# A change to a kernel

A Trainium2 kernel in raw Bass. Each change is traced through the code before it is run; then its result is given, and at the end why.

## The inputs

From the reference program:

~~~python
kernel_name = 'mk_vit_tower_cls_d4_tok_img768_r4_e8e918'
~~~

The reference program's inputs, by name, type and shape:

~~~text
x: float32 [16, 128, 192, 1]
cls_tok: float32 [1, 1, 192]
L0_tok_dw_w: float32 [192, 1, 7, 1]
L0_tok_pw_w: float32 [192, 192]
L0_tok_pw_b: float32 [192]
L0_tok_ln_g: float32 [192]
L0_tok_ln_b: float32 [192]
L0_attn_qkv_w: float32 [576, 192]
L0_attn_proj_w: float32 [192, 192]
L0_attn_proj_b: float32 [192]
L0_ffn_gate_w: float32 [192, 16]
L0_ffn_gate_b: float32 [16]
L0_ffn_bias: float32 [16]
L0_ffn_Wu: float32 [16, 192, 128]
L0_ffn_bu: float32 [16, 128]
L0_ffn_Wg: float32 [16, 192, 128]
L0_ffn_bg: float32 [16, 128]
L0_ffn_Wd: float32 [16, 128, 192]
L0_ffn_bd: float32 [16, 192]
L0_ffn_sWu: float32 [192, 128]
L0_ffn_sbu: float32 [128]
L0_ffn_sWg: float32 [192, 128]
L0_ffn_sbg: float32 [128]
L0_ffn_sWd: float32 [128, 192]
L0_ffn_sbd: float32 [192]
L1_attn_f_in_w: float32 [768, 192]
L1_attn_f_conv_w: float32 [384, 4]
L1_attn_f_conv_b: float32 [384]
L1_attn_f_xproj_w: float32 [44, 384]
L1_attn_f_dt_w: float32 [384, 12]
L1_attn_f_dt_b: float32 [384]
L1_attn_f_A_log: float32 [384, 16]
L1_attn_f_D_skip: float32 [384]
L1_attn_f_out_w: float32 [192, 384]
L1_attn_b_in_w: float32 [768, 192]
L1_attn_b_conv_w: float32 [384, 4]
L1_attn_b_conv_b: float32 [384]
L1_attn_b_xproj_w: float32 [44, 384]
L1_attn_b_dt_w: float32 [384, 12]
L1_attn_b_dt_b: float32 [384]
L1_attn_b_A_log: float32 [384, 16]
L1_attn_b_D_skip: float32 [384]
L1_attn_b_out_w: float32 [192, 384]
L1_attn_ln_g: float32 [192]
L1_attn_ln_b: float32 [192]
L1_ffn_w1: float32 [768, 192]
L1_ffn_b1: float32 [768]
L1_ffn_alpha_w1: float32 [768]
L1_ffn_alpha_a1: float32 [192]
L1_ffn_w2: float32 [192, 768]
L1_ffn_b2: float32 [192]
L1_ffn_alpha_w2: float32 [192]
L1_ffn_alpha_a2: float32 [768]
L2_attn_W_qkv: float32 [192, 576]
L2_attn_b_qkv: float32 [576]
L2_attn_W_proj: float32 [192, 192]
L2_attn_b_proj: float32 [192]
L2_attn_W_gp: float32 [192, 49]
L2_attn_alpha: float32 [1]
L2_ffn_router_w: float32 [192, 8]
L2_ffn_w_gate: float32 [8, 192, 192]
L2_ffn_w_up: float32 [8, 192, 192]
L2_ffn_w_down: float32 [8, 192, 192]
L2_ffn_ws_gate: float32 [192, 768]
L2_ffn_ws_up: float32 [192, 768]
L2_ffn_ws_down: float32 [768, 192]
L2_ffn_sg_w: float32 [192, 1]
L2_ffn_sg_b: float32 [1]
L3_attn_Wq: float32 [192, 192]
L3_attn_Wk: float32 [192, 192]
L3_attn_Wv: float32 [192, 192]
L3_attn_bv: float32 [192]
L3_attn_Wmix: float32 [12, 192]
L3_attn_Wcb: float32 [12, 192]
L3_attn_Wproj: float32 [192, 192]
L3_attn_bproj: float32 [192]
L3_ffn_router_w: float32 [8, 192]
L3_ffn_w1: float32 [8, 192, 768]
L3_ffn_w2: float32 [8, 768, 192]
~~~

## The kernel

This version passes the check below. Parts that the changes do not touch are left out, as marked.

~~~python
from contextlib import ExitStack, contextmanager
import concourse.bass as bass
from concourse import mybir
ALU = mybir.AluOpType
ACT = mybir.ActivationFunctionType
AX = mybir.AxisListType
F32 = mybir.dt.float32
BF16 = mybir.dt.bfloat16
ds = bass.ds
ITEMS = 16
PATCHES = 128
N = PATCHES + 1
D = 192
HALF = D // 2
# ... lines 15 to 18 left out
RT = 86
# ... lines 20 to 26 left out
    def sb(self, name, shape, dt=F32):
        return self.ctx.enter_context(self.nc.sbuf_tensor(f"{self.name}_{name}", shape, dt))
    def ps(self, name, shape, dt=F32):
        return self.ctx.enter_context(self.nc.psum_tensor(f"{self.name}_{name}", shape, dt))
# ... lines 31 to 52 left out
def layer_norm(nc, dram, h, xn, name, prefetch=None, epsilon=1e-5):
    PER = TILE // RT
    with Stage(nc, name) as st:
        averager = st.sb("averager", [HALF, HALF])
        ident = st.sb("ident", [RT, RT])
# ... lines 58 to 68 left out
        consts = st.sem("consts")
# ... lines 70 to 79 left out
        def cols(t):
            return slice(t * TILE, (t + 1) * TILE)
        with st.block() as block:
# ... lines 83 to 154 left out
            def _(dve):
# ... lines 156 to 163 left out
                def scale(t):
# ... lines 165 to 181 left out
PAIR = 2
# ... lines 183 to 187 left out
def embed_tokens(nc, dram, h, xn):
    TAPS = 7
    PAD = TAPS // 2
    G = 2
    COLS = G * PATCHES
    STEPS = ITEMS // G
    with Stage(nc, "embed") as st:
        x = st.sb("x", [HALF, 2, ITEMS, PATCHES + 2 * PAD])
        empty = st.sb("empty", [BLK, 1, ROW])
        taps = st.sb("taps", [HALF, 2, TAPS])
        diag = st.sb("diag", [HALF, 2, TAPS, HALF])
# ... lines 199 to 201 left out
        cols = st.sb("cols", [HALF, 4, 2])
# ... lines 203 to 211 left out
        y_ps = st.ps("y_ps", [HALF, 2, COLS])
# ... lines 213 to 217 left out
        consts = st.sem("consts")
# ... lines 219 to 240 left out
        with st.block() as block:
# ... lines 242 to 307 left out
            def _(act):
# ... lines 309 to 313 left out
                def copy_y(s):
                    act.wait_ge(y_done, s + 1)
                    for m in range(2):
                        act.activation(y[:, m, :], y_ps[:, m, :], ACT.Identity,
                                       bias=cols[:, 0, m:m + 1]).then_inc(y_ready, 1)
                copy_conv(0)
                copy_y(0)
                def step(s, first, last):
# ... lines 322 to 332 left out
                    for m in range(2):
                        act.activation(h_items[:, m, ds(s * G, G), 1:N],
                                       normed[:, m, :].rearrange("p (b n) -> p b n", b=G), ACT.Relu,
                                       bias=cols[:, 2, m:m + 1], scale=cols[:, 1, m:m + 1]).then_inc(h_ready, 1)
# ... lines 337 to 361 left out
def linear_attention(nc, dram, h, xn):
    HEAD = 16
    SCALE = HEAD ** -0.5
# ... lines 365 to 524 left out
ROW = D + 2
# ... lines 526 to 534 left out
def route(nc, dram, h, xn, name, E, k, extra, choose, prefetch, prefetched, x_tok, pos, pick, home, epsilon=1e-5):
    W = E + extra
    NB = slots_of(E, k)
    with Stage(nc, name + "_route") as st:
        w = st.sb("w", [HALF, 2, W])
        ident = st.sb("ident", [BLK, BLK])
# ... lines 541 to 551 left out
        before = st.sb("before", [BLK, TC, E, E], BF16)
# ... lines 553 to 573 left out
        consts = st.sem("consts")
# ... lines 575 to 590 left out
        with st.block() as block:
# ... lines 592 to 600 left out
            def _(pool):
# ... lines 602 to 605 left out
                pool.memset(ones[:], 1.0).then_inc(consts, 1)
                pool.wait_ge(consts, 4)
                pool.affine_select(out=above[:], in_=ones[:], compare_op=ALU.is_ge, fill=0.0, base=-1,
                                   pattern=[[1, BLK]], channel_multiplier=-1).then_inc(consts, 1)
                pool.memset(valid[:, 0:TC - 1], 1.0).then_inc(consts, 1)
                pool.memset(valid[:, TC - 1:], 0.0).then_inc(consts, 1)
                pool.memset(keep[:], 1.0).then_inc(consts, 1)
                pool.wait_ge(consts, 8)
                pool.memset(valid[0:TAIL, TC - 1:], 1.0).then_inc(consts, 1)
                pool.memset(keep[:, :, 0:1], 0.0).then_inc(consts, 1)
                pool.iota(block_no[:], pattern=[[1, NB]], base=0, channel_multiplier=0,
                          allow_small_or_imprecise_dtypes=True).then_inc(consts, 1)
            @block.tensor
            def _(pe):
# ... lines 620 to 657 left out
                pe.wait_ge(consts, 5)
                pe.wait_ge(taken_ready, 1)
                flat = [t[:].rearrange("p e c -> p (e c)") for t in (taken16, earlier16)]
# ... lines 661 to 665 left out
            def _(act):
                def roots(g):
# ... lines 668 to 670 left out
                    act.activation(std[0:n, c0:c0 + cn], mv[0:n, c0:c0 + cn, 1], ACT.Sqrt,
                                   bias=eps[0:n]).then_inc(std_ready, 1)
                def evacuate(g):
                    c0, cn = TGROUPS[g]
                    n = chunk_rows(c0)
                    for ch in range(c0, c0 + cn):
                        act.wait_ge(xt_done, ch + 1)
                        act.activation(xn[:, :, chunk_cols(ch)],
                                       xt_ps[:, ch % 2, 0:2 * BLK].rearrange("p (m n) -> p m n", m=2)[:, :, 0:n],
                                       ACT.Copy).then_inc(xn_ready, 1)
# ... lines 681 to 685 left out
                act.wait_ge(consts, 2)
# ... lines 687 to 693 left out
                act.activation(f["exps"][:], f["logits"][:], ACT.Exp).then_inc(exp_ready, 1)
            @block.vector
            def _(dve):
                count = [0]
                def link(ins):
                    count[0] += 1
                    ins.then_inc(chain, 1)
# ... lines 701 to 703 left out
                def last(ap, n):
# ... lines 705 to 727 left out
                def normalise(g):
# ... lines 729 to 733 left out
                    for i in range(cn):
                        ins = dve.tensor_scalar(x_tok[0:n, c0 + i, 0, 0:D], ht(g, i, n), mv[0:n, c0 + i, 0:1],
                                                rstd[0:n, c0 + i:c0 + i + 1], ALU.subtract, ALU.mult)
                    ins.then_inc(normed, 1)
# ... lines 738 to 743 left out
                dve.wait_ge(consts, 11)
# ... lines 745 to 812 left out
def shared_mlp(nc, xn, name, units, bias, y, y_scale, w_full, w_down, ident, weights, scatter):
    U = len(units)
    NG = len(TGROUPS)
    with Stage(nc, name + "_dense") as st:
# ... lines 817 to 823 left out
        y_ps = st.ps("y_ps", [BLK, 4 // per_bank, 512])
# ... lines 825 to 839 left out
        with st.block() as block:
# ... lines 841 to 888 left out
            def _(act):
                def take_weights(t):
# ... lines 891 to 895 left out
                    act.activation(wt[:, 0:n], wt_ps[:, 0:n], ACT.Copy).then_inc(wt_ready, 1)
                def take(t):
# ... lines 898 to 900 left out
                    for i in range(cn):
                        ins = act.activation(y[0:n, c0 + i, :], y_part(i, n), ACT.Copy,
                                             scale=1.0 if y_scale is None else y_scale[0:n, c0 + i:c0 + i + 1])
                    ins.then_inc(y_read, 1)
# ... lines 905 to 907 left out
                for t in range(NG):
                    tokens, n = span(t)
                    for u in range(U):
# ... lines 911 to 914 left out
                        act.activation(s[:, q % 2, 0:n], up_ps[:, q % 2, 0:n], ACT.Silu,
                                       bias=0.0 if bias is None else bias[:, 0, u:u + 1]).then_inc(s_ready, 1)
# ... lines 917 to 935 left out
def expert_blocks(nc, h, name, E, k, W, HID, pieces, act_fn, ones_row, up, down, weights, x_tok, home, xs, z, ident,
# ... lines 937 to 939 left out
    gated = W > HID
# ... lines 941 to 945 left out
    with Stage(nc, name + "_mlp") as st:
# ... lines 947 to 957 left out
        y_ps = st.ps("y_ps", [BLK, 512])
# ... lines 959 to 980 left out
        with st.block() as block:
# ... lines 982 to 1086 left out
            def _(act):
                def take_x(b):
                    act.wait_ge(xt_done, b + 1)
                    act.activation(xt[0:HALF, b % 2], xt_ps[0:HALF, 0:2 * BLK].rearrange("p (m n) -> p m n", m=2),
                                   ACT.Copy).then_inc(xt_ready, 1)
# ... lines 1092 to 1107 left out
            def _(dve):
# ... lines 1109 to 1130 left out
                def sum_rows(g):
# ... lines 1132 to 1134 left out
                    parts = [x_tok[0:m, c0:c0 + cn, j, 0:D] for j in range(2)]
# ... lines 1136 to 1142 left out
                    for i, part in enumerate(parts[1:]):
                        if i == 1 and k == 4:
                            dve.wait_ge(half_ready, g + 1)
                        if i:
                            dve.wait_ge(part_ready, g * (len(parts) - 2) + i)
                        dve.tensor_tensor(out, out if i else parts[0], part, ALU.add).then_inc(
# ... lines 1149 to 1161 left out
def routed_stage(nc, st, dram, name, E, k, extra):
    return dict(x_tok=st.sb("x_tok", [BLK, TC, k, ROW]), pos=st.sb("pos", [BLK, k, TC], mybir.dt.uint32),
                pick=st.sb("pick", [BLK, k + extra, TC]), home=st.sb("home", [1, slots_of(E, k)], mybir.dt.int32),
                ident=st.sb("ident", [BLK, BLK]), scattered=st.dma_sem("scattered"), weights=st.sem("weights"))
def grouped_experts(nc, dram, h, xn):
    E, HID, BIG, K = 16, 128, 1e30, 4
# ... lines 1168 to 1211 left out
def shared_experts(nc, dram, h, xn):
    E, HID, SHARED, K = 8, 192, 768, 2
# ... lines 1214 to 1243 left out
def gelu_experts(nc, dram, h, xn):
    E, HID, K = 8, 768, 2
    with Stage(nc, "geluexp") as st:
# ... lines 1247 to 1253 left out
        expert_blocks(nc, h, "geluexp", E, K, HID, HID, (HID // 128, 128), ACT.Gelu_apprx_tanh, False, up, down, weights,
                      r["x_tok"], r["home"], xs, z, r["ident"], r["scattered"],
# ... lines 1256 to 1258 left out
IC = INNER // 128
STATES = 16
DCONV = 4
RANK = 12
MG = 2
MT = MG * N
MTILES = ITEMS // MG
AHEAD = 2
# ... lines 1267 to 1271 left out
def mamba(nc, xn, mout, weights, ident, sel, loaded):
    PREP = [("u", 0), ("u", 1), ("u", 2), ("conv", 0), ("conv", 1), ("conv", 2), ("xd", 0),
            ("dt", 0), ("dt", 1), ("dt", 2), ("z", 0), ("z", 1), ("z", 2)]
    SLOTS = [("conv", 0), ("conv", 1), ("conv", 2), None, ("xd", 0), ("dt", 0), ("dt", 1), ("dt", 2),
# ... lines 1276 to 1280 left out
    def slots(first, last):
        count, out = 0, []
        for piece in SLOTS:
            kept = [] if piece is None or (first and piece[0] == "out") or (last and piece[0] != "out") else [piece]
            out.append([(count + i, k, c) for i, (k, c) in enumerate(kept)])
# ... lines 1286 to 1289 left out
    def run(body):
        for t in range(STEPS):
            body(t, t % 2, t == 0, t == LAST)
    def back(t):
        return t >= MTILES
    def of(t):
# ... lines 1296 to 1332 stand in the diff
            @block.gpsimd
            def _(pool):
                pool.memset(upad[:], 0.0).then_inc(sem["zeroed"], 1)
                pool.memset(zeros[:], 0.0).then_inc(sem["zeroed"], 1)
                pool.memset(decay[:], 0.0).then_inc(sem["zeroed"], 1)
                def copy(out, in_):
                    return pool.tensor_scalar(out, in_, 1.0, 0.0, ALU.mult, ALU.add)
                def prepare(t, q, read):
                    count = [0]
                    def then(ins):
                        count[0] += 1
                        ins.then_inc(sem["own_step"], 1)
# ... lines 1345 to 1351 stand in the diff
                    then(copy(xd_part[:], xd_rest[:]))
                    then(copy(parts[64:96, q, :], xd_part[64:96, :]))
                    then(pool.tensor_tensor(xd_rest[:], xd_rest[:], xd_part[:], ALU.subtract))
                    copy(parts[96:128, q, :], xd_rest[96:128, :]).then_inc(sem["parts_ready"], 1)
                    pool.wait_ge(sem["parts_ready"], t + 1)
                    pool.wait_ge(sem["soft_step"], 4 * t + 2)
                    then(pool.tensor_scalar(series[:], soft[:], -1 / 4, 1 / 3, ALU.mult, ALU.add))
                    then(pool.tensor_tensor(series[:], series[:], soft[:], ALU.mult))
                    then(pool.tensor_scalar(series[:], series[:], 1.0, -1 / 2, ALU.mult, ALU.add))
                    then(pool.tensor_tensor(series[:], series[:], soft[:], ALU.mult))
                    then(pool.tensor_scalar(series[:], series[:], 1.0, 1.0, ALU.mult, ALU.add))
                    pool.tensor_tensor(series[:], series[:], soft[:], ALU.mult).then_inc(sem["series_ready"], 1)
                    pool.wait_ge(sem["small_ready"], 2 * t)
                    pool.wait_ge(sem["soft_step"], 4 * t + 4)
                    pool.wait_ge(sem["decay_ready"], STATES * (t - 1))
                    pool.wait_ge(sem["inject_ready"], STATES * (t - 1))
                    pool.wait_ge(sem["series_ready"], t)
                    pool.tensor_tensor(dt[:, q], pre[:], log[:], ALU.add).then_inc(sem["dt_ready"], 1)
                    pool.wait_ge(sem["dt_ready"], t + 1)
                    pool.wait_ge(sem["uc_ready"], t + 1)
                    pool.tensor_tensor(dtu[:, q], dt[:, q], uc[:, q], ALU.mult).then_inc(sem["dtu_ready"], 1)
                pool.wait_ge(sem["zeroed"], 3)
                pool.wait_ge(sem["dtu_ready"], 1)
                def body(t, p, first, last):
                    at = {(k, c): i for slot in slots(first, last) for i, k, c in slot}
                    w0 = pieces_before(t, first)
                    if not last:
                        prepare(t + 1, 1 - p, w0 + at["xd", 0] + 1)
                run(body)
            @block.tensor
            def _(pe):
                pe.wait_ge(loaded, LOADED)
                def piece(t, q, kind, c, w, none_before=False):
                    if not none_before:
                        pe.wait_ge(sem["work_read"], w)
                    if kind in ("u", "z"):
                        col = (c if kind == "u" else IC + c) * 128
                        for j in range(2):
                            mm = pe.matmul(work_ps[:, 0:MT], of(t)["in_w"][:, j, col:col + 128], xn[:, j, tile(t)],
                                           start=(j == 0), stop=(j == 1))
                    elif kind == "conv":
                        for k in range(DCONV):
                            shift = 2 * (DCONV - 1) - k if back(t) else k
                            mm = pe.matmul(work_ps[:, 0:MT].rearrange("p (b n) -> p b n", b=MG), diag[:, int(back(t)), c, k, :],
                                           upad[:, c, :, shift:shift + N], start=(k == 0), stop=(k == DCONV - 1))
# ... lines 1397 to 1403 stand in the diff
                                       stop=True)
# ... lines 1405 to 1424 stand in the diff
                def body(t, p, first, last):
# ... lines 1426 to 1441 stand in the diff
                            if kind == "out":
                                piece(t - 1, 1 - p, kind, c, w0 + i)
                            elif kind == "u":
                                piece(min(t + 2, LAST), p, kind, c, w0 + i)
                            else:
# ... lines 1447 to 1454 stand in the diff
            @block.scalar
            def _(act):
                act.wait_ge(loaded, LOADED)
                act.wait_ge(sem["zeroed"], 1)
                for d, w in enumerate((weights["f"], weights["b"])):
# ... lines 1460 to 1479 stand in the diff
                            act.wait_ge(sem["soft_step"], 4 * t + 1)
                            act.activation(soft[:], soft[:], ACT.Exp, scale=-1.0).then_inc(sem["soft_step"], 1)
                            act.wait_ge(sem["soft_step"], 4 * t + 2)
                            act.activation(log[:], soft[:], ACT.Ln, bias=1.0).then_inc(sem["soft_step"], 1)
                            act.activation(pre[:], pre[:], ACT.Relu).then_inc(sem["soft_step"], 1)
# ... lines 1485 to 1501 stand in the diff
                    act.wait_ge(sem["work_read"], read)
                    act.activation(uc[:, q], uc[:, q], ACT.Silu).then_inc(sem["uc_ready"], 1)
                for i, (kind, c) in enumerate(PREP):
                    piece(0, 0, kind, c, i, True)
                    if (kind, c) == ("conv", IC - 1):
                        silu_u(0, i + 1)
# ... lines 1508 to 1510 left out
                act.wait_ge(sem["dt_ready"], 1)
                for n in range(AHEAD):
                    decays(0, n, 0)
                def body(t, p, first, last):
                    w0 = pieces_before(t, first)
                    def silu_z():
                        act.wait_ge(sem["work_read"], w0)
                        act.activation(sz[:, p], sz[:, p], ACT.Silu).then_inc(sem["sz_ready"], 1)
                    for n, slot in enumerate(slots(first, last)):
                        if not first or n >= 2:
                            act.wait_ge(sem["scanned"], t * STATES + n - 1)
                        if n + AHEAD < STATES:
                            decays(t, n + AHEAD, p)
                        elif not last:
                            act.wait_ge(sem["dt_ready"], t + 2)
                            decays(t + 1, n + AHEAD - STATES, 1 - p)
                        for i, kind, c in slot:
# ... lines 1528 to 1531 left out
                        if n == SILU_AT and not last:
                            silu_u(1 - p, w0 + IC)
                            silu_z()
                    if last:
                        silu_z()
                run(body)
                act.wait_ge(sem["mout_ready"], LAST)
                for m in range(2):
                    piece(LAST, LAST % 2, "out", m, pieces_before(LAST, False) + 2 + m, False)
            @block.vector
            def _(dve):
# ... lines 1543 to 1550 stand in the diff
                def flags(t):
                    dve.wait_ge(sem["soft_step"], 4 * t + 2)
                    dve.tensor_scalar(small[:], soft[:], SMALL, None, ALU.is_lt).then_inc(sem["small_ready"], 1)
                def choose_log(t):
                    dve.wait_ge(sem["small_ready"], 2 * t - 1)
                    dve.wait_ge(sem["series_ready"], t)
                    dve.wait_ge(sem["soft_step"], 4 * t + 3)
                    dve.copy_predicated(log[:], small[:], series[:]).then_inc(sem["small_ready"], 1)
                def first_tile():
                    count = [0]
                    def then(ins):
                        count[0] += 1
                        ins.then_inc(sem["first_step"], 1)
                        dve.wait_ge(sem["first_step"], count[0])
                    dve.wait_ge(sem["work_read"], len(PREP) - 6)
                    then(dve.tensor_copy(xd_part[:], xd[:]))
                    dve.tensor_copy(parts[0:64, 0, :], xd_part[0:64, :])
                    then(dve.tensor_tensor(xd_rest[:], xd[:], xd_part[:], ALU.subtract))
                    then(dve.tensor_copy(xd_part[:], xd_rest[:]))
                    dve.tensor_copy(parts[64:96, 0, :], xd_part[64:96, :])
                    then(dve.tensor_tensor(xd_rest[:], xd_rest[:], xd_part[:], ALU.subtract))
                    dve.tensor_copy(parts[96:128, 0, :], xd_rest[96:128, :]).then_inc(sem["parts_ready"], 1)
                    dve.wait_ge(sem["soft_step"], 2)
                    dve.tensor_scalar(small[:], soft[:], SMALL, None, ALU.is_lt)
                    then(dve.tensor_scalar(series[:], soft[:], -1 / 4, None, ALU.mult))
                    for shift in (1 / 3, -1 / 2, 1.0):
                        then(dve.scalar_tensor_tensor(out=series[:], in0=series[:], scalar=shift, in1=soft[:],
                                                      op0=ALU.add, op1=ALU.mult))
                    dve.wait_ge(sem["soft_step"], 4)
                    then(dve.copy_predicated(log[:], small[:], series[:]))
                    dve.tensor_tensor(dt[:, 0], pre[:], log[:], ALU.add).then_inc(sem["dt_ready"], 1)
                    dve.wait_ge(sem["dt_ready"], 1)
                    dve.wait_ge(sem["uc_ready"], 1)
# ... lines 1584 to 1596 stand in the diff
                    dve.tensor_tensor(mout[:, :, tile(t)], o[:], base[:, :, tile(t)],
                                      ALU.add).then_inc(sem["mout_ready"], 1)
# ... lines 1599 to 1628 stand in the diff
                        if n == FLAGS_AT and not last:
                            flags(t + 1)
                        if n == CHOOSE_AT and not last:
                            choose_log(t + 1)
                        if n == COLLECT_AT and not first:
                            at = {(k, c): i for slot in slots(first, last) for i, k, c in slot}
                            collect(t - 1, pieces_before(t, first) + at["out", 1] + 1)
# ... lines 1636 to 1638 left out
def add_scaled(nc, h, normed, cols, loaded, count):
    with Stage(nc, "addscaled") as st:
        scaled = st.sb("scaled", [HALF, 2, T])
        scaled_ready = st.sem("scaled_ready")
        with st.block() as block:
            @block.scalar
            def _(act):
                act.wait_ge(loaded, count)
                for t in range(0, TILES, 2):
                    for m in range(2):
                        part = slice(t * TILE, (t + 2) * TILE)
                        act.activation(scaled[:, m, part], normed[:, m, part], ACT.Identity, bias=cols[:, 1, m:m + 1],
                                       scale=cols[:, 0, m:m + 1]).then_inc(scaled_ready, 1)
            @block.vector
            def _(dve):
                for t in range(0, TILES, 2):
                    part = slice(t * TILE, (t + 2) * TILE)
                    dve.wait_ge(scaled_ready, t + 2)
                    dve.tensor_tensor(h[:, :, part], h[:, :, part], scaled[:, :, part], ALU.add)
def bidirectional_mamba(nc, dram, h, xn):
    with Stage(nc, "mamba") as st:
        mout = st.sb("mout", [HALF, 2, T])
        ident = st.sb("ident", [128, 128])
        sel = st.sb("sel", [128, 2 * STATES, 128], BF16)
# ... lines 1663 to 1665 left out
        for which in ("f", "b"):
            weights[which] = dict(
                in_w=st.sb("in_w_" + which, [HALF, 2, 2 * INNER]),
                x_w=st.sb("x_w_" + which, [128, IC, 128]),
                dt_w=st.sb("dt_w_" + which, [RANK, INNER]),
                out_w=st.sb("out_w_" + which, [128, IC, D]),
                cols=st.sb("cols_" + which, [128, IC, DCONV + 3]),
                A_log=st.sb("A_log_" + which, [128, IC, STATES]))
        def loads(sp):
# ... lines 1675 to 1678 left out
            sp.dma_start(ident[:], dram["ident"]).then_inc(loaded, 16)
            sp.dma_start(sel[:], dram["state_sel"]).then_inc(loaded, 16)
# ... lines 1681 to 1686 left out
def quantised_mlp(nc, dram, h, xn):
    HID = 768
# ... lines 1689 to 1691 left out
    with Stage(nc, "quant") as st:
# ... lines 1693 to 1716 left out
        def loads(sp):
            for dst, src in ((step_a1, "quant_a1"), (step_a2, "quant_a2"), (w1, "quant_w1"), (w2, "quant_w2"),
                             (hid_cols, "quant_hid"), (out_cols, "quant_out")):
                sp.dma_start(dst[:], dram[src]).then_inc(loaded, 16)
# ... lines 1721 to 1725 left out
        y_ps = st.ps("y_ps", [HALF, 2, 512])
# ... lines 1727 to 1737 left out
        with st.block() as block:
# ... lines 1739 to 1770 left out
            def _(act):
                act.wait_ge(ready, 1)
                def step(t, first):
                    if not first:
                        act.wait_ge(gq_step, 3 * t)
                    for k in range(K):
                        act.wait_ge(up_done, t * K + k + 1)
                        act.activation(g[:, k, :], up_ps[:, k % 2, 0:TILE], ACT.Gelu, bias=hid_cols[:, 1, k:k + 1],
                                       scale=scale1[:, k:k + 1]).then_inc(g_ready, 1)
# ... lines 1780 to 1782 left out
                    for m in range(2):
                        act.activation(y[:, m, :], y_ps[:, m, 0:TILE], ACT.Identity, bias=out_cols[:, 1, m:m + 1],
                                       scale=scale2[:, m:m + 1]).then_inc(y_ready, 1)
                steps(act, TILES, step)
            @block.vector
            def _(dve):
                count = [0]
                def link(ins):
                    count[0] += 1
                    ins.then_inc(chain, 1)
# ... lines 1793 to 1827 left out
def group_attention(nc, dram, h, xn):
    GP = 49
    SCALE = D ** -0.5
    P = 65
    with Stage(nc, "groupattn") as st:
# ... lines 1833 to 1835 left out
        cols = st.sb("cols", [HALF, 3, 2])
        v_bias = st.sb("v_bias", [P, D])
        ident = st.sb("ident", [P, P])
# ... lines 1839 to 1851 left out
        bias = st.sb("bias", [P, PAIR, 2])
# ... lines 1853 to 1860 left out
        def loads(sp):
            for dst, src in ((w_qkv, "groupattn_qkv"), (w_proj, "groupattn_proj"), (w_gp, "groupattn_gp"),
                             (cols, "groupattn_cols")):
                sp.dma_start(dst[:], dram[src]).then_inc(loaded, 16)
            sp.dma_start(v_bias[:], dram["groupattn_v_bias"].broadcast_to([P, D])).then_inc(loaded, 16)
            sp.dma_start(a[:, 0:1], dram["groupattn_alpha"].broadcast_to([P, 1])).then_inc(loaded, 16)
            sp.dma_start(ident[:], dram["ident"][0:P, 0:P]).then_inc(loaded, 16)
# ... lines 1868 to 1878 left out
        sem = {n: st.sem(n) for n in names}
        with st.block() as block:
# ... lines 1881 to 1961 left out
            def _(act):
                act.wait_ge(loaded, 112)
                act.activation(a[:, 1:2], a[:, 0:1], ACT.Exp, scale=-1.0).then_inc(sem["a_step"], 1)
                def step(s, first):
                    for i in range(PAIR):
                        b = 2 * s + i
                        act.wait_ge(sem["qkv_done"], b + 1)
                        for m in range(2):
                            act.activation(q[:, i, m, :], q_ps[i][:, m, :], ACT.Identity,
                                           bias=cols[:, 0, m:m + 1]).then_inc(sem["q_ready"], 1)
# ... lines 1972 to 1977 left out
                    for i in range(PAIR):
                        b = 2 * s + i
                        act.wait_ge(sem["bias_ready"], b + 1)
                        for c in range(2):
                            act.activation(e[:, i, c, :], s_ps[i][:, c, :], ACT.Exp, bias=bias[:, i, c:c + 1],
                                           scale=SCALE, accum_out=total[:, i, c:c + 1]).then_inc(sem["e_ready"], 1)
                        act.wait_ge(sem["gwt_done"], b + 1)
                        act.activation(gwt[:, i], gwt_ps[i], ACT.Copy).then_inc(sem["gwt_ready"], 1)
                    for i in range(PAIR):
                        b = 2 * s + i
                        act.wait_ge(sem["wtt_done"], b + 1)
                        act.activation(wtt[:, i], wtt_ps[i], ACT.Copy).then_inc(sem["wtt_ready"], 1)
                    for i in range(PAIR):
                        b = 2 * s + i
                        act.wait_ge(sem["out_done"], b + 1)
                        act.activation(heads[:, i], out_ps[i], ACT.Copy).then_inc(sem["heads_ready"], 1)
                steps(act, PAIRS, step)
            @block.vector
            def _(dve):
# ... lines 1997 to 2005 left out
                def step(s, first):
# ... lines 2007 to 2021 left out
                    for i in range(PAIR):
# ... lines 2023 to 2026 left out
                        dve.tensor_scalar(bias[:, i], top[:, i], -SCALE, None, ALU.mult).then_inc(sem["bias_ready"], 1)
# ... lines 2028 to 2055 left out
def collaborative_attention(nc, dram, h, xn):
    H, HEAD = 12, 16
    SCALE = HEAD ** -0.5
    R = (HALF + H, HALF)
    W = HEAD + 1
# ... lines 2061 to 2072 left out
    with Stage(nc, "collab") as st:
# ... lines 2074 to 2078 left out
        cols = st.sb("cols", [HALF, 1, 2])
        v_bias = st.sb("v_bias", [128, D])
        ident = st.sb("ident", [128, 128])
# ... lines 2082 to 2089 left out
        def loads(sp):
            for dst, src in ((w_q, "collab_q"), (w_k, "collab_k"), (w_v, "collab_v"), (w_proj, "collab_proj"),
                             (mixing, "collab_mixing"), (cols, "collab_cols"), (cls_mask, "collab_cls_mask"),
                             (cls_sum, "collab_cls_sum"), (ident, "ident")):
                sp.dma_start(dst[:], dram[src]).then_inc(loaded, 16)
# ... lines 2095 to 2102 left out
        with Stage(nc, "collabproj") as pst:
# ... lines 2104 to 2146 left out
            with pst.block() as block:
# ... lines 2148 to 2162 left out
                def _(pe):
# ... lines 2164 to 2223 left out
                    for g in range(2):
                        flat = xa[:, g].rearrange("p h d -> p (h d)")
# ... lines 2226 to 2236 left out
                def _(act):
                    for t in range(TILES):
                        act.wait_ge(projected, t + 1)
                        act.activation(q_all[0:HALF, :, t * TILE:(t + 1) * TILE], q_ps[:, :, 0:TILE],
                                       ACT.Copy).then_inc(q_copied, 1)
                    act.wait_ge(x_shifted, 1)
                    act.activation(xe[:], xe[:], ACT.Exp, scale=SCALE).then_inc(xe_ready, 1)
                    act.wait_ge(zeroed, 4)
                    act.wait_ge(xet_done, 1)
                    act.activation(own(xet[:]), xet_ps, ACT.Copy).then_inc(xet_ready, 1)
                    act.activation(own(xec[:]), xec_ps, ACT.Copy).then_inc(xet_ready, 1)
                    act.wait_ge(xh_done, 1)
                    act.activation(xheads[:], xh_ps, ACT.Copy).then_inc(xheads_ready, 1)
# ... lines 2250 to 2328 left out
        with st.block() as block:
# ... lines 2330 to 2336 left out
            def _(pe):
# ... lines 2338 to 2366 left out
                def turn_heads(b):
# ... lines 2368 to 2370 left out
                    flat = att[:].rearrange("p h d -> p (h d)")
# ... lines 2372 to 2516 left out
    for which, (w, bias) in enumerate((("Wu", "bu"), ("Wg", "bg"))):
# ... lines 2518 to 2539 left out
    for which in ("f", "b"):
# ... lines 2541 to 2604 left out
~~~

## The check

Each version is built for the chip and then run in the instruction-level simulator with its race detector on. The run must end, and the outputs must be finite and agree with the reference within bounds. A version can fail by a data race, a semaphore race, a deadlock, NaN or inf, wrong values, a read of memory that it has not written, or a refusal by the build. The simulator fills memory that was never written with NaN and refuses most reads of bytes that still belong to an earlier tile.

## Change 1, to the kernel above

~~~diff
--- before.py
+++ after.py
@@ -1296,37 +1296,37 @@
         return weights["b" if back(t) else "f"]
     with Stage(nc, "mamba_scan") as st:
         A = st.sb("A", [128, 2, IC, STATES])
-        diag = st.sb("diag", [128, 2, IC, DCONV, 128])
+        diag = st.sb("diag", [128, 2, IC, DCONV + 1, 128])
         upad = st.sb("upad", [128, IC, MG, N + 2 * (DCONV - 1)])
-        uc = st.sb("uc", [128, 2, IC, MT])
-        sz = st.sb("sz", [128, 2, IC, MT])
+        uc = st.sb("uc", [128, 2, MG, IC, N])
+        sz = st.sb("sz", [128, 2, MG, IC, N])
         xd = st.sb("xd", [128, MT])
         xd_rest = st.sb("xd_rest", [128, MT])
         xd_part = st.sb("xd_part", [128, MT], BF16)
         zeros = st.sb("zeros", [128, MT])
         parts = st.sb("parts", [128, 2, MT], BF16)
-        pre = st.sb("pre", [128, IC, MT])
-        soft = st.sb("soft", [128, IC, MT])
-        log = st.sb("log", [128, IC, MT])
-        series = st.sb("series", [128, IC, MT])
-        small = st.sb("small", [128, IC, MT], mybir.dt.uint32)
-        dt = st.sb("dt", [128, 2, IC, MT])
-        dtu = st.sb("dtu", [128, 2, IC, MT])
-        decay = st.sb("decay", [128, AHEAD + 2, IC, MG, N])
-        inject = st.sb("inject", [128, 2, IC, MT])
-        state = st.sb("state", [128, 2, IC, MT])
-        seen = st.sb("seen", [128, 2, IC, MT])
-        yd = st.sb("yd", [128, IC, MT])
-        gated = st.sb("gated", [128, IC, MT])
+        pre = st.sb("pre", [128, MG, IC, N])
+        soft = st.sb("soft", [128, MG, IC, N])
+        log = st.sb("log", [128, MG, IC, N])
+        series = st.sb("series", [128, MG, IC, N])
+        small = st.sb("small", [128, MG, IC, N], mybir.dt.uint32)
+        dt = st.sb("dt", [128, 2, MG, IC, N])
+        dtu = st.sb("dtu", [128, 2, MG, IC, N])
+        decay = st.sb("decay", [128, AHEAD + 2, MG, IC, N])
+        state = st.sb("state", [128, 2, MG, IC, N])
+        seen = st.sb("seen", [128, 2, MG, IC, N])
+        gated = st.sb("gated", [128, MG, IC, N])
         o = st.sb("o", [HALF, 2, MT])
         work_ps = st.ps("work_ps", [128, 512])
-        y_ps = st.ps("y_ps", [128, IC, 512])
+        y_ps = st.ps("y_ps", [128, MG, 512])
         b_ps = st.ps("b_ps", [128, 2, 512])
-        c_ps = st.ps("c_ps", [128, 2, 512])
+        c_ps = st.ps("c_ps", [128, 512])
+        inject_ps = st.ps("inject_ps", [128, MG * 512])
         names = ("zeroed consts a_ready work_done work_read uc_ready sz_ready parts_ready soft_step small_ready "
-                 "own_step dt_ready dtu_ready bc_done decay_ready inject_ready scanned seen_ready summed yd_ready "
+                 "own_step dt_ready dtu_ready b_done c_done decay_ready inject_ready scanned seen_ready summed "
                  "gated_ready mout_ready series_ready first_step").split()
         sem = {n: st.sem(n) for n in names}
+        in_ps = slice(512 - IC * N, 512 + IC * N)
         def tile(t):
             return slice(t % MTILES * MT, (t % MTILES + 1) * MT)
         with st.block() as block:
@@ -1345,7 +1345,7 @@
                         pool.wait_ge(sem["own_step"], count[0])
                     pool.sem_clear(sem["own_step"])
                     pool.wait_ge(sem["work_read"], read)
-                    pool.wait_ge(sem["bc_done"], STATES * (t - 1))
+                    pool.wait_ge(sem["c_done"], STATES * (t - 1))
                     then(pool.tensor_tensor(xd_part[:], xd[:], zeros[:], ALU.add))
                     then(copy(parts[0:64, q, :], xd_part[0:64, :]))
                     then(pool.tensor_tensor(xd_rest[:], xd[:], xd_part[:], ALU.subtract))
@@ -1397,7 +1397,7 @@
                     elif kind == "xd":
                         pe.wait_ge(sem["uc_ready"], t + 1)
                         for k in range(IC):
-                            mm = pe.matmul(work_ps[:, 0:MT], of(t)["x_w"][:, k, :], uc[:, q, k, :], start=(k == 0),
+                            mm = pe.matmul(work_ps[:, 0:MT], of(t)["x_w"][:, k, :], uc[:, q, :, k, :], start=(k == 0),
                                            stop=(k == IC - 1))
                     elif kind == "dt":
                         mm = pe.matmul(work_ps[:, 0:MT], of(t)["dt_w"][:, c * 128:(c + 1) * 128], xd[0:RANK, :], start=True,
@@ -1405,20 +1405,23 @@
                     else:
                         pe.wait_ge(sem["gated_ready"], t + 1)
                         for k in range(IC):
-                            mm = pe.matmul(work_ps[0:HALF, 0:MT], of(t)["out_w"][:, k, c * HALF:(c + 1) * HALF], gated[:, k, :],
+                            mm = pe.matmul(work_ps[0:HALF, 0:MT], of(t)["out_w"][:, k, c * HALF:(c + 1) * HALF], gated[:, :, k, :],
                                            start=(k == 0), stop=(k == IC - 1))
                     mm.then_inc(sem["work_done"], 1)
-                def broadcast(n, q):
-                    pe.matmul(b_ps[:, n % 2, 0:MT], sel[:, n, :], parts[:, q, :], start=True, stop=True)
-                    pe.matmul(c_ps[:, n % 2, 0:MT], sel[:, STATES + n, :], parts[:, q, :], start=True,
-                              stop=True).then_inc(sem["bc_done"], 1)
+                def broadcast_b(n, q):
+                    pe.matmul(b_ps[:, n % 2, 0:MT], sel[:, n, :], parts[:, q, :], start=True,
+                              stop=True).then_inc(sem["b_done"], 1)
+                def broadcast_c(n, q):
+                    pe.matmul(c_ps[:, 0:MT], sel[:, STATES + n, :], parts[:, q, :], start=True,
+                              stop=True).then_inc(sem["c_done"], 1)
                 for i, (kind, c) in enumerate(PREP):
                     if i == IC:
-                        pe.wait_ge(sem["consts"], 2 * IC * DCONV)
+                        pe.wait_ge(sem["consts"], 2 * IC * (DCONV + 1))
                     if (kind, c) == ("z", 0):
                         pe.wait_ge(sem["parts_ready"], 1)
                         for n in range(AHEAD):
-                            broadcast(n, 0)
+                            broadcast_b(n, 0)
+                        broadcast_c(0, 0)
                     piece(0, 0, kind, c, i, i == 0)
                 for c in range(IC):
                     piece(1, 1, "u", c, len(PREP) + c)
@@ -1426,16 +1429,25 @@
                     w0 = pieces_before(t, first)
                     for n, slot in enumerate(slots(first, last)):
                         pe.wait_ge(sem["seen_ready"], t * STATES + n + 1)
+                        if n + 1 < STATES:
+                            broadcast_c(n + 1, p)
+                        elif not last:
+                            broadcast_c(0, 1 - p)
                         if n + AHEAD < STATES:
-                            broadcast(n + AHEAD, p)
+                            broadcast_b(n + AHEAD, p)
                         elif not last:
                             pe.wait_ge(sem["parts_ready"], t + 2)
-                            broadcast(n + AHEAD - STATES, 1 - p)
+                            broadcast_b(n + AHEAD - STATES, 1 - p)
                         def add_seen():
-                            for c in range(IC):
-                                mm = pe.matmul(y_ps[:, c, 0:MT], ident[:], seen[:, n % 2, c, :], start=(n == 0),
+                            for b in range(MG):
+                                mm = pe.matmul(y_ps[:, b, 0:IC * N], ident[:], seen[:, n % 2, b], start=(n == 0),
                                                stop=(n == STATES - 1))
                             mm.then_inc(sem["summed"], 1)
+                        def add_skip():
+                            for b in range(MG):
+                                for c in range(IC):
+                                    pe.matmul(y_ps[:, b, c * N:(c + 1) * N], diag[:, int(back(t)), c, DCONV, :],
+                                              uc[:, p, b, c, :], start=False, stop=False)
                         if n:
                             add_seen()
                         for i, kind, c in slot:
@@ -1447,8 +1459,9 @@
                                 piece(t + 1, 1 - p, kind, c, w0 + i)
                         if n == 0:
                             if not first:
-                                pe.wait_ge(sem["yd_ready"], IC * t)
+                                pe.wait_ge(sem["gated_ready"], t)
                             add_seen()
+                            add_skip()
                 run(body)
                 for m in range(2):
                     piece(LAST, LAST % 2, "out", m, pieces_before(LAST, False) + 2 + m)
@@ -1460,20 +1473,21 @@
                     act.activation(A[:, d], w["A_log"][:], ACT.Exp).then_inc(sem["a_ready"], 1)
                 act.wait_ge(sem["a_ready"], 3)
                 def piece(t, q, kind, c, w, fresh):
-                    def empty(out, func, src=work_ps[:, 0:MT], **kw):
+                    flat = work_ps[:, 0:MT]
+                    items = flat.rearrange("p (b n) -> p b n", b=MG)
+                    def empty(out, func, src, **kw):
                         act.wait_ge(sem["work_done"], w + 1)
                         act.activation(out, src, func, **kw).then_inc(sem["work_read"], 1)
                     if kind == "u":
-                        empty(upad[:, c, :, DCONV - 1:DCONV - 1 + N], ACT.Copy,
-                              src=work_ps[:, 0:MT].rearrange("p (b n) -> p b n", b=MG))
+                        empty(upad[:, c, :, DCONV - 1:DCONV - 1 + N], ACT.Copy, items)
                     elif kind == "conv":
                         if c == 0 and not fresh:
-                            act.wait_ge(sem["yd_ready"], IC * (t - 1))
-                        empty(uc[:, q, c, :], ACT.Identity, bias=of(t)["cols"][:, c, DCONV:DCONV + 1])
+                            act.wait_ge(sem["summed"], STATES * (t - 2) + 2)
+                        empty(uc[:, q, :, c, :], ACT.Identity, items, bias=of(t)["cols"][:, c, DCONV:DCONV + 1])
                     elif kind == "xd":
-                        empty(xd[:], ACT.Copy)
+                        empty(xd[:], ACT.Copy, flat)
                     elif kind == "dt":
-                        empty(pre[:, c, :], ACT.Identity, bias=of(t)["cols"][:, c, DCONV + 1:DCONV + 2])
+                        empty(pre[:, :, c, :], ACT.Identity, items, bias=of(t)["cols"][:, c, DCONV + 1:DCONV + 2])
                         if c == IC - 1:
                             act.wait_ge(sem["work_read"], w + 1)
                             act.activation(soft[:], pre[:], ACT.Abs).then_inc(sem["soft_step"], 1)
@@ -1485,17 +1499,16 @@
                     elif kind == "z":
                         if c == 0 and not fresh:
                             act.wait_ge(sem["gated_ready"], t - 1)
-                        empty(sz[:, q, c, :], ACT.Copy)
+                        empty(sz[:, q, :, c, :], ACT.Copy, items)
                     else:
-                        empty(o[:, c, :], ACT.Copy, src=work_ps[0:HALF, 0:MT])
+                        empty(o[:, c, :], ACT.Copy, work_ps[0:HALF, 0:MT])
                 def decays(t, n, q):
                     a, b = (0, N - 1) if back(t) else (1, N)
                     slot = n % (AHEAD + 2)
-                    items = dt[:, q].rearrange("p c (b n) -> p c b n", b=MG)
                     if t == MTILES and n < AHEAD + 2:
-                        act.activation(decay[:, slot, :, :, b:N], items[:, :, :, b:N], ACT.Copy, scale=0.0)
+                        act.activation(decay[:, slot, :, :, b:N], dt[:, q, :, :, b:N], ACT.Copy, scale=0.0)
                     for c in range(IC):
-                        ins = act.activation(decay[:, slot, c, :, a:b], items[:, c, :, a:b], ACT.Exp,
+                        ins = act.activation(decay[:, slot, :, c, a:b], dt[:, q, :, c, a:b], ACT.Exp,
                                              scale=A[:, int(back(t)), c, n:n + 1])
                     ins.then_inc(sem["decay_ready"], 1)
                 def silu_u(q, read):
@@ -1543,8 +1556,8 @@
                 dve.wait_ge(loaded, LOADED)
                 for d, w in enumerate((weights["f"], weights["b"])):
                     for c in range(IC):
-                        for k in range(DCONV):
-                            dve.tensor_scalar(diag[:, d, c, k, :], ident[:], w["cols"][:, c, k:k + 1], None,
+                        for k, col in enumerate([*range(DCONV), DCONV + 2]):
+                            dve.tensor_scalar(diag[:, d, c, k, :], ident[:], w["cols"][:, c, col:col + 1], None,
                                               ALU.mult).then_inc(sem["consts"], 1)
                 dve.wait_ge(sem["a_ready"], 2)
                 dve.tensor_scalar(A[:], A[:], -1.0, None, ALU.mult).then_inc(sem["a_ready"], 1)
@@ -1584,13 +1597,10 @@
                     dve.tensor_tensor(dtu[:, 0], dt[:, 0], uc[:, 0], ALU.mult).then_inc(sem["dtu_ready"], 1)
                 def gate(t, p):
                     dve.wait_ge(sem["summed"], STATES * (t + 1))
-                    for c in range(IC):
-                        dve.scalar_tensor_tensor(out=yd[:, c, :], in0=uc[:, p, c, :], scalar=of(t)["cols"][:, c, DCONV + 2:DCONV + 3],
-                                                 in1=y_ps[:, c, 0:MT], op0=ALU.mult,
-                                                 op1=ALU.add).then_inc(sem["yd_ready"], 1)
-                    dve.wait_ge(sem["yd_ready"], IC * (t + 1))
                     dve.wait_ge(sem["sz_ready"], t + 1)
-                    dve.tensor_tensor(gated[:], yd[:], sz[:, p], ALU.mult).then_inc(sem["gated_ready"], 1)
+                    dve.tensor_tensor(gated[:].rearrange("p b c n -> p b (c n)"), y_ps[:, :, 0:IC * N],
+                                      sz[:, p].rearrange("p b c n -> p b (c n)"),
+                                      ALU.mult).then_inc(sem["gated_ready"], 1)
                 def collect(t, read):
                     dve.wait_ge(sem["work_read"], read)
                     base = mout if back(t) else xn
@@ -1599,30 +1609,32 @@
                 first_tile()
                 def body(t, p, first, last):
                     s0 = t * STATES
-                    def inject_(n):
-                        dve.wait_ge(sem["bc_done"], s0 + n + 1)
-                        dve.tensor_tensor(inject[:, n % 2], dtu[:, p],
-                                          b_ps[:, n % 2, 0:MT].unsqueeze(1).broadcast_to([128, IC, MT]),
-                                          ALU.mult).then_inc(sem["inject_ready"], 1)
+                    def per_item(ps):
+                        return ps.rearrange("p (b n) -> p b n", b=MG).unsqueeze(2).broadcast_to([128, MG, IC, N])
+                    def inject(n):
+                        dve.wait_ge(sem["b_done"], s0 + n + 1)
+                        dve.tensor_tensor(inject_ps[:, in_ps].rearrange("p (b c n) -> p b c n", b=MG, c=IC), dtu[:, p],
+                                          per_item(b_ps[:, n % 2, 0:MT]), ALU.mult).then_inc(sem["inject_ready"], 1)
                     dve.wait_ge(sem["dtu_ready"], t + 1)
-                    inject_(0)
+                    inject(0)
                     for n in range(STATES):
-                        flat = [state[:, n % 2].rearrange("p c n -> p (c n)"),
-                                decay[:, n % (AHEAD + 2)].rearrange("p c b n -> p (c b n)"),
-                                inject[:, n % 2].rearrange("p c n -> p (c n)")]
+                        flat = [state[:, n % 2].rearrange("p b c n -> p (b c n)"),
+                                decay[:, n % (AHEAD + 2)].rearrange("p b c n -> p (b c n)"),
+                                inject_ps[:, in_ps]]
                         if back(t):
                             flat = [x[:, ::-1] for x in flat]
                         dve.wait_ge(sem["decay_ready"], s0 + n + 1)
                         dve.wait_ge(sem["inject_ready"], s0 + n + 1)
                         dve.tensor_tensor_scan(flat[0], flat[1], flat[2], 0.0, ALU.mult,
                                                ALU.add).then_inc(sem["scanned"], 1)
+                        dve.wait_ge(sem["scanned"], s0 + n + 1)
                         if n + 1 < STATES:
-                            inject_(n + 1)
-                        dve.wait_ge(sem["scanned"], s0 + n + 1)
+                            inject(n + 1)
+                        dve.wait_ge(sem["c_done"], s0 + n + 1)
                         if not first or n >= 2:
                             dve.wait_ge(sem["summed"], s0 + n - 1)
                         dve.tensor_tensor(seen[:, n % 2], state[:, n % 2],
-                                          c_ps[:, n % 2, 0:MT].unsqueeze(1).broadcast_to([128, IC, MT]),
+                                          per_item(c_ps[:, 0:MT]),
                                           ALU.mult).then_inc(sem["seen_ready"], 1)
                         if n == 0 and not first:
                             gate(t - 1, 1 - p)
~~~

### Trace

1. Inventory of the diff, in order.
   - Tiles: `diag` gains a fifth tap. `uc`, `sz`, `pre`, `soft`, `log`, `series`, `small`, `dt`, `dtu`, `decay`, `state`, `seen` and `gated` go from (c, b, n) to (b, c, n). `inject` and `yd` leave SBUF. `y_ps` becomes 2 banks, `c_ps` 1, and `inject_ps` is new.
   - Semaphores: `bc_done` splits into `b_done` and `c_done`; `yd_ready` goes.
   - Pool: the `parts` guard becomes `c_done`.
   - PE: `xd` and `out` read strided operands, the broadcasts split, `consts` target is 30, and `add_seen` and `add_skip` run per item.
   - ACT: (b, n) views, and the `uc` guard becomes `summed`.
   - DVE: the extra diagonal, `gate` in one instruction, inject into PSUM, and the `scanned` wait moved earlier.

2. PSUM space. work 1, y 2, b 2, c 1 and inject 2 banks make 8 of 8 (before: 1+3+2+2 = 8). If laid out in order, `inject_ps` starts at 12 KiB. IC*N = 387, so `in_ps` is 125..898, 774 columns: item 0 ends at 511 in the first bank and item 1 starts at 512. Each matmul output stays within one bank: `y_ps[:, b, 0:387]`, `work_ps[:, 0:258]`. SBUF shrinks: diag adds 3072 bytes per partition, while inject (6192) and yd (3096) leave.

3. Operand legality. The Trainium skill's PSUM page allows a VectorE instruction one PSUM tensor input and 4-byte writes. Inject reads `dtu` (SBUF) and `b_ps`, and writes fp32 PSUM. The scan reads `decay` (SBUF) and `inject_ps`. Seen reads `state` and `c_ps`; gate reads `y_ps` and `sz`. One PSUM input each. The broadcast view is [2, 3 with step 0, 129], three free dimensions, within the three-dimensional tensor_tensor form. The matmuls stream a [128, 2, 129] or [128, 3, 129] operand into a flat output of 258 or 387 columns; element counts agree, though the skill does not say whether the builder wants equal ranks.

4. Is the scan order still right? All three flattened views run (b, c, n). Forward decays fill columns 1..128 and leave column 0 at the memset zero, so each (b, c) run resets. Backward at t = MTILES writes zero into column 128 of all four slots while Exp fills 0..127, and the reversed view meets 128 first. Values match.

5. `inject_ps` has a single buffer; can inject(n+1) overwrite it under scan n? `dve.wait_ge(sem["scanned"], s0 + n + 1)` now stands before `inject(n + 1)`. Across tiles, the n = 15 wait precedes the next `inject(0)`. In the other direction, the scan waits `inject_ready` s0+n+1. Only DVE touches these banks, so neither hazard remains.

6. `b_ps`: the prologue fills banks 0 and 1. After `seen_ready` n+1, PE writes b(n+2) into bank n%2; inject(n) finished before scan n and hence before that increment. Meanwhile inject(n+1) may read only the other bank. At n = 14 PE waits `parts_ready` t+2 and writes the next tile's b(0) into bank 0; n = 15 writes bank 1.

7. `c_ps` has one bank. c(0) is issued in the prologue after `parts_ready` 1. Seen(n) waits `c_done` s0+n+1, and c(n+1) waits `seen_ready` s0+n+1, so reads and writes alternate. At n = 15 `broadcast_c(0, 1 - p)` stands textually before that iteration's parts wait; does it read unfinished parts? Iteration 14 already passed `pe.wait_ge(sem["parts_ready"], t + 2)` on the same queue. For t = 0, n = 15, c(0) of tile 1 raises `c_done` to 17, which seen(0) of tile 1 needs. The counts meet.

8. Pool overwrites parts[q] for tile t after `c_done` 16(t-1). That includes c(15) of tile t-2, issued at n = 14; b(15) was issued at n = 13. The skill's TensorE page says matmuls complete in program order, so b(15) is covered too.

9. `y_ps` accumulation. At n = 0, `add_seen` runs with start=True over 0:387 of each item bank and sets those bits. `add_skip` then adds six matmuls with start=False on columns c*129..c*129+128, and states 1..15 add more. Start is never repeated in that bank before the gate, so no partial sum is lost. The diagonal holds `cols` index DCONV+2 = 6 of 7, the column the old gate used. 2*3*5 = 30 increments match `2 * IC * (DCONV + 1)`.

10. Does `add_skip` see the right `uc`? The xd piece of tile t waited `uc_ready` t+1 earlier on PE, and that increment comes from the Silu. Overwriting: conv of tile t waits `summed` 16(t-2)+2, which is add_seen(1) of tile t-2. That was issued after add_skip at n = 0, so in-order completion covers it. It also implies inject(0) of t-2, hence `dtu_ready`, so Pool's read is over. For t = 2 the target is 2; for t = 3 it is 18.

11. At t = 1 the formula gives -14 where the old one gave 0, unless `fresh` is true there. The body's call is left out, so whether this wait is emitted is not shown. Nothing needs protection at t = 1, since uc[1] has no earlier reader. Whether the builder takes a negative target is not stated.

12. Gate. The removed `yd` chain carried the waits `yd_ready` on PE, ACT and DVE. PE now waits `gated_ready` t, which comes after gate(t-1) has read `y_ps`. Can this block? gate(t-1) needs `summed` 16t, reached in iteration 15 of tile t-1, and `sz_ready` t, issued by ACT in body t-1. PE runs slot 0's pieces before the wait, and DVE reaches gate after seen(0), whose c(0) is already issued. No cycle forms. The old reader of `gated` is ended by `collect`, which waits `work_read` before the next gate.

13. `seen[n%2]`: its write waits `summed` s0+n-1, that is add_seen(n-2). At t > 0, n = 0 this is s0-1, state 14 of the previous tile. `dt` and `dtu` keep guards `decay_ready` and `inject_ready` 16(t-1), still incremented sixteen times a tile.

14. Weighing. The riskiest new access is the single-buffered `inject_ps`, closed by the moved `scanned` wait; next is `add_skip`'s late read of `uc`, closed by the +2 in the `summed` target. What remains are builder questions: a possible negative wait and matmul operand ranks. No printed line leads to a failure, so a pass is forecast.

Verdict before the run: it passes the check (chance of passing: 82 in 100).

### Result

The version passed the check.

## Why change 1 passed

A near version failed with a data race:

~~~text
RaceCondition: Single-core race (core 0)
WRITE(mamba_scan_inject_ps) without proper synchronization with prior op READ(mamba_scan_inject_ps) which is DVE instruction #653, but this WRITE is only synchronized with DVE instructions through #652.
[cut]
~~~

From that version to this one:

~~~diff
--- before.py
+++ after.py
@@ -1628,7 +1628,7 @@
                         dve.tensor_tensor_scan(flat[0], flat[1], flat[2], 0.0, ALU.mult,
                                                ALU.add).then_inc(sem["scanned"], 1)
+                        dve.wait_ge(sem["scanned"], s0 + n + 1)
                         if n + 1 < STATES:
                             inject(n + 1)
-                        dve.wait_ge(sem["scanned"], s0 + n + 1)
                         dve.wait_ge(sem["c_done"], s0 + n + 1)
                         if not first or n >= 2:
~~~

`inject_ps` is the riskiest place. The SBUF `inject` tile had two slots chosen by `n % 2`; the PSUM tile has one, so `inject(n + 1)` writes the columns that scan n reads as `inject_ps[:, in_ps]`.

What keeps it right is `dve.wait_ge(sem["scanned"], s0 + n + 1)`, placed ahead of `inject(n + 1)`. That count is reached only when scan n has completed. Before the next tile's `inject(0)`, the same wait at n = 15 has already passed.

The near version differs only in that position: the write came first and the wait second. Its message names a WRITE to `mamba_scan_inject_ps` against a prior READ by DVE #653, synchronized only through #652. The reader is likely scan n and #652 likely its inject, already waited on through `inject_ready`; the message does not print either instruction.

The rule comes from the message: a later DVE write needs a wait or an explicit drain that covers an earlier DVE read of the same bytes, and queue order is not accepted. The Trainium skill's VectorE page measures the related read-after-write case as unsafe without one; it does not report this write-after-read case. In the earlier kernel the two slots kept that early write off the tile being scanned.

On a chip. No chip run of this version is shown, and a pass in the simulator leaves that open.

The trace in hindsight. The forecast was right. Step 5 decided it: it asked whether `inject(n+1)` can overwrite the buffer under scan n and closed this with the moved `scanned` wait, the one line that separates the two versions. Recounted: `in_ps` covers 125 to 898, 774 columns; PSUM is 1+2+2+1+2 = 8 banks; `consts` is 2*3*5 = 30; `c_done` is 1+15+1 = 17 for tile 1's c(0); the `uc` target is 2 at t = 2 and 18 at t = 3.

Step 11 rested on a left-out call. In it `fresh` is True at t = 1, so the wait with the target of -14 is not emitted. The doubt in step 3 about matmul operand ranks is settled: the build accepts them.

To carry over. When a double-buffered scratch tile becomes a single buffer, check that the next write waits on the completion semaphore of the last read, even when both run on VectorE, and that the wait stands before the write.
